# A change to a kernel

A Trainium2 kernel in raw Bass. Each change is traced through the code before it is run; then its result is given, and at the end why.

## The inputs

From the reference program:

~~~python
kernel_name = 'mk_gnn_resnorm_d1_gnn_r64_184bc8'
_drawn_inputs = setup_inputs
def setup_inputs(seed: int=0):
    np.random.seed(seed)
    _w = jnp.asarray
    def _rec_inputs():
        import jax
        import jax.numpy as jnp
        _gk = jax.random.key(seed)
        x = -0.0003713 + 1 * jax.random.normal(jax.random.fold_in(_gk, 1), (50000, 256), jnp.float32)
        src = jax.random.randint(jax.random.fold_in(_gk, 2), (25000,), 0, 50000, jnp.int32)
        dst = jnp.minimum((50000 * jax.random.uniform(jax.random.fold_in(_gk, 3), (25000,)) ** 2.0).astype(jnp.int32), 49999)
        _o = jnp.argsort(dst, stable=True)
        src = src[_o]
        dst = dst[_o]
        return (x, src, dst)
    x, src, dst = _rec_inputs()
    def _L0_gnn_setup():
        import jax, jax.numpy as jnp
        import numpy as np
        N = 50000
        E = 500000
        D = 256
        key = jax.random.key(seed)
        ks = jax.random.split(key, 12)
        s = 0.02
        x = jax.random.normal(ks[0], (N, D), dtype=jnp.float32)
        edge_index = jax.random.randint(ks[1], (2, E), 0, N, dtype=jnp.int64)
        W1 = jax.random.normal(ks[2], (D, 2 * D), dtype=jnp.float32) * s
        b1 = jax.random.normal(ks[3], (D,), dtype=jnp.float32) * s
        W2 = jax.random.normal(ks[4], (D, D), dtype=jnp.float32) * s
        b2 = jax.random.normal(ks[5], (D,), dtype=jnp.float32) * s
        w_ih = jax.random.normal(ks[6], (3 * D, D), dtype=jnp.float32) * s
        w_hh = jax.random.normal(ks[7], (3 * D, D), dtype=jnp.float32) * s
        b_ih = jax.random.normal(ks[8], (3 * D,), dtype=jnp.float32) * s
        b_hh = jax.random.normal(ks[9], (3 * D,), dtype=jnp.float32) * s
        gamma = jnp.ones((D,), dtype=jnp.float32)
        beta = jnp.zeros((D,), dtype=jnp.float32)
        return {'x': x, 'edge_index': edge_index, 'W1': W1, 'b1': b1, 'W2': W2, 'b2': b2, 'w_ih': w_ih, 'w_hh': w_hh, 'b_ih': b_ih, 'b_hh': b_hh, 'gamma': gamma, 'beta': beta}
    _L0_gnn_all = _L0_gnn_setup()
    _L0_gnn_in = {k: v for k, v in _L0_gnn_all.items() if k in ('W1', 'b1', 'W2', 'b2', 'w_ih', 'w_hh', 'b_ih', 'b_hh', 'gamma', 'beta')}
    del _L0_gnn_all
    return {'x': x, 'src': src, 'dst': dst, 'L0_gnn_W1': _L0_gnn_in['W1'], 'L0_gnn_b1': _L0_gnn_in['b1'], 'L0_gnn_W2': _L0_gnn_in['W2'], 'L0_gnn_b2': _L0_gnn_in['b2'], 'L0_gnn_w_ih': _L0_gnn_in['w_ih'], 'L0_gnn_w_hh': _L0_gnn_in['w_hh'], 'L0_gnn_b_ih': _L0_gnn_in['b_ih'], 'L0_gnn_b_hh': _L0_gnn_in['b_hh'], 'L0_gnn_gamma': _L0_gnn_in['gamma'], 'L0_gnn_beta': _L0_gnn_in['beta']}
def setup_inputs(seed=0):
    import zlib
    import numpy as np
    out = dict(_drawn_inputs(seed))
    spreads = {'L0_gnn_gamma': (1.0, 0.2), 'L0_gnn_beta': (0.0, 0.1)}
    factors = {'L0_gnn_W1': 7.12,
     'L0_gnn_b1': 8.0,
     'L0_gnn_W2': 6.92,
     'L0_gnn_b2': 8.0,
     'L0_gnn_w_ih': 6.696,
     'L0_gnn_b_ih': 5.35,
     'L0_gnn_b_hh': 8.0}
    for name, (base, spread) in spreads.items():
        noise = np.random.default_rng([zlib.crc32(name.encode()), seed]).standard_normal(out[name].shape)
        drawn = base * np.exp(spread * noise) if base else spread * noise
        out[name] = jnp.asarray(drawn.astype(out[name].dtype))
    for name, factor in factors.items():
        out[name] = (out[name] * factor).astype(out[name].dtype)
    return out
~~~

## The kernel

This version passes the check below. Parts that the changes do not touch are left out, as marked.

~~~python
from contextlib import ExitStack
import numpy as np
import concourse.bass as bass
from concourse import mybir
P = 128
D = 256
KC = D // P
G3 = 3 * D
NODES = 50000
EDGES = 25000
BLOCKS = 392
PAIRS = BLOCKS // 2
NODES_PAD = BLOCKS * P
TILES = 196
EDGES_PAD = TILES * P
QUAD = 4
SPAN = QUAD * P
LAG = 2 * QUAD
QU = 4
TURNS = PAIRS // QU
XE = 4
EU = 4
LOC = G3
HALF = G3 + 4
ROW = 2 * HALF
SLOTS = P - 2
# ... lines 27 to 29 left out
T_LOW = 8
CODE_EXP = 127 + 10 - 24
EPS_LN = 1e-5
EPS_CNT = 1e-8
C_IDENT, C_LOWER, C_UPTO, C_IOTA = 0, P, 2 * P, 3 * P
# ... lines 35 to 52 left out
def gnn_layer(nc, x, xt, src, dst, w1t, b1, w2, b2, wiht, whht, bih, bhh, gamma, beta, consts, out):
    f32, f32r, i32 = mybir.dt.float32, mybir.dt.float32r, mybir.dt.int32
# ... lines 55 to 57 left out
    with ctx:
        def sb(name, shape, dt=f32, until=ctx):
            return until.enter_context(nc.sbuf_tensor(name, shape, dt))
        def sem(name):
            return ctx.enter_context(nc.semaphore(name))
# ... lines 63 to 66 left out
        counts = nc.dram_tensor("counts", [2, BLOCKS * P], f32, kind="Internal").ap()
        cst = sb("cst", [P, C_ALL])
        ident = cst[:, C_IDENT:C_IDENT + P]
# ... lines 70 to 73 left out
        srci, dsti = sb("srci", [P, TILES], i32), sb("dsti", [P, TILES], i32)
        blkf, locf, ranks = (sb(n, [P, TILES]) for n in ("blkf", "locf", "ranks"))
        slot_row = sb("slot_row", [P, BLOCKS], i32)
        slot_used = sb("slot_used", [P, BLOCKS])
        rcount = sb("rcount", [P, BLOCKS])
        whh = sb("whh", [P, KC, G3])
        bias_hn = sb("bias_hn", [P, D], f32r)
# ... lines 81 to 86 stand in the diff
        levels = sb("levels", [1, 1], i32)
        early = ExitStack()
        before, put = sb("before", [P, ROW], f32r, until=early), sb("put", [P, ROW], f32r, until=early)
        total = sb("total", [P, 2, G3], until=early)
        bias_c, bias_gate = sb("bias_c", [P, G3], until=early), sb("bias_gate", [P, G3], until=early)
        edges_of, at_least_1 = sb("edges_of", [P, BLOCKS], until=early), sb("at_least_1", [P, BLOCKS], until=early)
        count_rows = sb("count_rows", [P, 4, 2, P], until=early)
# ... lines 94 to 104 stand in the diff
        rank = sb("rank", [P, 2], until=early)
        picked = sb("picked", [P, BLOCKS], fp16, until=early)
        setup = ExitStack()
        stage = sb("stage", [P, 2 * KC, D], until=setup)
# ... lines 109 to 129 stand in the diff
        uu, yy = sb("uu", [P, QU, 2 * D]), sb("yy", [P, QU, 2 * D])
        pn = [ctx.enter_context(nc.psum_tensor(f"banks{i}", [P, 2, 2, 512], f32)) for i in range(2)]
        pe_t, p_cum = pn[0][:, 0, 0, :], pn[0][:, 0, 1, :]
        p_tab, p_cnt = pn[0][:, 1, 0, :], pn[0][:, 1, 1, :]
        p_hid, p_g = pn[1][:, 0, :, :], pn[1][:, 1, :, :]
        ld_e, ld_c, ld_w1, ld_w = sem("ld_e"), sem("ld_c"), sem("ld_w1"), sem("ld_w")
        idx_ready, w1_hi, w1_ready = sem("idx_ready"), sem("w1_hi"), sem("w1_ready")
        b2_ready, wc_mm, wc_hi, wc_lo = sem("b2_ready"), sem("wc_mm"), sem("wc_hi"), sem("wc_lo")
        rb_mm, rb_cp, rb_step, rb_ready = sem("rb_mm"), sem("rb_cp"), sem("rb_step"), sem("rb_ready")
        cn_ready, cn_mm, cn_cp, cn_put = sem("cn_ready"), sem("cn_mm"), sem("cn_cp"), sem("cn_put")
        idx_now = sem("idx_now")
        got_src, got_dst, e_stored = sems("got_src", XE), sems("got_dst", XE), sems("e_stored", EU)
        e_xt, e_hi, e_lo = sem("e_xt"), sem("e_hi"), sem("e_lo")
        e_hid, e_sil, e_sh, e_sl = sems("e_hid", KC), sems("e_sil", KC), sems("e_sh", KC), sems("e_sl", KC)
        e_g, e_gh, e_gl, e_loc = sems("e_g", 2), sems("e_gh", 2), sems("e_gl", 2), sem("e_loc")
        e_oh, e_cum, e_rank, e_one, e_tab = (sem(n) for n in ("e_oh", "e_cum", "e_rank", "e_one", "e_tab"))
        pool_passed, dve_passed, sp_passed = sem("pool_passed"), sem("dve_passed"), sem("sp_passed")
        t_step, tab_ready, rc_step, rc_ready = sem("t_step"), sem("tab_ready"), sem("rc_step"), sem("rc_ready")
        node_const, mg_zero = sem("node_const"), sem("mg_zero")
        lv_top, lv_row, lv_ready = sem("lv_top"), sem("lv_row"), sem("lv_ready")
        v_init, v_cn = sem("v_init"), sem("v_cn")
        v_zero, v_oh, v_tab, v_step, v_rows = (sem(n) for n in ("v_zero", "v_oh", "v_tab", "v_step", "v_rows"))
# ... lines 152 to 157 left out
        S = {n: sem(n) for n in names}
        def need(eng, s, value):
            if not isinstance(value, int) or value > 0:
                eng.wait_ge(s, value)
        def need_apart(eng, passed, s, value):
            need(eng, s, value)
            eng.sem_inc(passed)
# ... lines 165 to 168 left out
        def quad(g, u):
            return g * 2 + u // QUAD
        def has_tile(g, u):
            return not isinstance(g, int) or 0 <= slot(g, u) < TILES
        def has_quad(g, u):
# ... lines 174 to 187 stand in the diff
            return q // 2 + 1 if isinstance(q, int) else (q - u) // 2 + u // 2 + 1
        def node_turns(eng, parts, first, last):
            def step(q, u):
                for part, lag in parts:
                    if not isinstance(q, int) or 0 <= q + lag < PAIRS:
                        part(q + lag, (u + lag) % QU)
            head = QU * (-(min(lag for _, lag in parts) // QU) + 1)
            tail = PAIRS - QU * -(-max(lag for _, lag in parts) // QU)
            for q in range(first, head):
                step(q, q % QU)
            with eng.Fori(head // QU, tail // QU) as g:
                for u in range(QU):
                    step(g * QU + u, u)
            for q in range(tail, PAIRS + last):
                step(q, q % QU)
        block = ctx.enter_context(nc.Block())
        W_LOADS = 12
# ... lines 205 to 210 stand in the diff
            sp.dma_start(dsti[:, :], dst.rearrange("(p t) -> p t", p=P)).then_inc(ld_e, 16)
# ... lines 212 to 228 stand in the diff
            def store_messages(g, u):
                g, u = ago(g, u, LAG)
                if has_tile(g, u):
                    t = slot(g, u)
                    sp.wait_ge(e_gl[0], t + 1)
                    sp.wait_ge(e_gl[1], t + 1)
                    sp.wait_ge(e_loc, t + 1)
# ... lines 236 to 254 stand in the diff
                        sp.dma_start(sums[h][bass.ds(q * P, P), :], put[:, :].bitcast(f32)).then_inc(v_put, 16)
                        need_apart(sp, sp_passed, v_put, q * 32 + (16 * h + 16))
                sp.wait_ge(cn_put, 32 * len(CHUNKS))
                with sp.Fori(0, n_levels) as lv:
                    with sp.Fori(0, PAIRS) as q:
                        for h in range(2):
                            n = lv * BLOCKS + q * 2 + h
                            sp.dma_start(before[:, :].bitcast(f32), sums[h][bass.ds(q * P, P), :]).then_inc(v_prev, 16)
                            need_apart(sp, sp_passed, v_add, n + 1)
                            sp.dma_start(sums[h][bass.ds(q * P, P), :], put[:, :].bitcast(f32)).then_inc(v_put, 16)
# ... lines 265 to 287 left out
        def gather(dst_tile, table, rows, done, bound=None):
# ... lines 289 to 293 left out
        def _(pool):
            last_row = pool.to_reg(EDGES_PAD - 1)
            pool.wait_ge(ld_e, 32)
            def gather_edges(t0, turn_no, side):
# ... lines 298 to 300 left out
                nc.gpsimd.tensor_copy(src_now[:, side, :], srci[:, bass.ds(t0, XE)]).then_inc(idx_now, 1)
                nc.gpsimd.tensor_copy(dst_now[:, side, :], dsti[:, bass.ds(t0, XE)]).then_inc(idx_now, 1)
                pool.wait_ge(idx_now, 2 * turn_no + 2)
                for u in range(XE):
                    need_apart(pool, pool_passed, e_xt, t0 + (u - XE + 1))
                    gather(xsrc[:, u, :], src_now[:, side, u:u + 1], x, got_src[u])
                    gather(xdst[:, u, :], dst_now[:, side, u:u + 1], x, got_dst[u])
            E_TURNS = TILES // XE
            gather_edges(0, 0, 0)
            nc.gpsimd.memset(halves[:, :], -0.5).then_inc(node_const, 1)
# ... lines 311 to 320 stand in the diff
                    nc.gpsimd.tensor_copy(rows_now[:, 2 * u:2 * u + 4], slot_row[:, bass.ds(2 * q, 4)])\
                        .then_inc(idx_now, 1)
                    pool.wait_ge(idx_now, 2 * E_TURNS + duo(q, u))
                def gather_rows(q, u):
                    if u % 2 == 0 and not summed:
                        copy_rows(q, u)
                    for h in range(2):
                        to = mg[:, u, h, :].bitcast(f32)
                        need_apart(pool, pool_passed, S[f"n_sg{h}"], q - QU + 1)
                        if summed:
                            nc.gpsimd.dma_start(to, sums[h][bass.ds(q * P, P), :])\
                                .then_inc(got_m[2 * u + h], 16)
# ... lines 333 to 339 stand in the diff
                        .then_inc(S["n_xb"], 1)
                def inv_std1(q, u):
                    if u % 2 == 1:
                        pool.wait_ge(S["n_v1"], duo(q, u))
                        need(pool, S["n_u"], q - QU + 1)
# ... lines 345 to 347 left out
                            in1=halves[:, :], op=ALU.pow).then_inc(S["n_r1"], 1)
                def inv_std2(q, u):
                    pool.wait_ge(S["n_v2"], q + 1)
# ... lines 351 to 357 stand in the diff
            with pool.If(n_levels > 1):
                with pool.Fori(0, n_levels) as lv:
                    with pool.Fori(0, BLOCKS) as b:
                        n = lv * BLOCKS + b
                        pool.wait_ge(v_rows, lv + 1)
# ... lines 363 to 367 left out
                pool.wait_ge(tab_ready, 2)
# ... lines 369 to 372 left out
        def _(act):
# ... lines 374 to 392 left out
            def edge_message_hi(g, u, part):
                t = slot(g, u)
                n0, n1 = ((0, 2 * D), (2 * D, G3))[part]
# ... lines 396 to 398 left out
            def edge_slot(g, u):
# ... lines 400 to 407 left out
            for n in range(QUAD):
                edge_slot(0, n)
            for i in range(KC):
                act.wait_ge(wc_mm, i + 1)
                for c, (n0, n1) in enumerate(((0, 2 * D), (2 * D, G3))):
                    nc.scalar.activation(wsh[:, i, n0:n1], (p_hid, p_g)[i][:, c, 0:n1 - n0], ACT.Copy).then_inc(wc_hi, 1)
# ... lines 414 to 424 stand in the diff
                nc.scalar.activation(rz[:, u % 2, h, :], pn[u % 2][:, h, 0, :], ACT.Sigmoid).then_inc(S[f"n_rz{h}"], 1)
            def gates0(q, u):
                gates(q, u, 0)
# ... lines 428 to 435 left out
            def tanh(q, u):
                act.wait_ge(S["n_npre"], q + 1)
                need(act, S["n_xn"], q - 1)
                nc.scalar.activation(nt[:, u % 2, :], npre[:, u % 2, :], ACT.Tanh).then_inc(S["n_tanh"], 1)
            def last_norm(q, u):
                act.wait_ge(S["n_nmr"], q + 1)
                need(act, n_stored[u], 16 * nth(q, u))
                for h in range(2):
                    last = nc.scalar.activation(yy[:, u, h * D:(h + 1) * D], uu[:, u, h * D:(h + 1) * D],
                                                ACT.Identity, bias=nmr[:, u, h:h + 1], scale=rs2[:, u, h:h + 1])
                last.then_inc(S["n_y"], 1)
            def squares(q, u):
                act.wait_ge(S["n_nm2"], q + 1)
                need(act, S["n_v2"], q - QU + 1)
                need(act, n_stored[u], 16 * nth(q, u))
                for h in range(2):
# ... lines 452 to 461 stand in the diff
        def _(dve):
            dve.wait_ge(ld_e, 32)
            dve.wait_ge(ld_c, 16)
# ... lines 465 to 468 left out
            nc.vector.tensor_copy(blocks[:, :], cst[:, C_BLOCK:C_BLOCK + BLOCKS]).then_inc(idx_ready, 1)
            nc.vector.tensor_scalar(iota1[:, :], cst[:, C_IOTA:C_IOTA + P], 1.0, None, ALU.add).then_inc(idx_ready, 1)
            nc.vector.tensor_scalar(pairi[:, :], srci[:, :], 8, None, ALU.arith_shift_right).then_inc(idx_ready, 1)
            nc.vector.tensor_scalar(parity[:, :], srci[:, :], 1, None, ALU.bitwise_and).then_inc(idx_ready, 1)
            nc.vector.tensor_scalar(place[:, :], srci[:, :], 1, None, ALU.arith_shift_right).then_inc(idx_ready, 1)
            nc.vector.memset(ones[:, :].bitcast(f32), 1.0).then_inc(idx_ready, 1)
            nc.vector.memset(ranks[:, :], 0.0).then_inc(idx_ready, 1)
# ... lines 476 to 480 left out
            nc.vector.scalar_tensor_tensor(out=blkf[:, :], in0=pairf[:, :], scalar=2.0, in1=parityf[:, :],
                                           op0=ALU.mult, op1=ALU.add).then_inc(idx_ready, 1)
            nc.vector.tensor_scalar(locf[:, :], loci[:, :], 1.0, None, ALU.add).then_inc(idx_ready, 1)
            dve.wait_ge(idx_ready, N_IDX)
# ... lines 485 to 494 stand in the diff
                dve.wait_ge(e_hi, t + 1)
                need(dve, e_hid[1], k - 1)
                nc.vector.tensor_tensor(el[at], pe_t.rearrange("p (c e) -> p c e", c=2 * KC), eh[at].bitcast(f32),
                                        ALU.subtract).then_inc(e_lo, 1)
            def edge_block(g, u):
                t = slot(g, u)
                need(dve, e_tab, t - 1)
# ... lines 502 to 528 left out
            def edge_message_lo(g, u, part):
                t = slot(g, u)
                n0, n1 = ((0, 2 * D), (2 * D, G3))[part]
# ... lines 532 to 537 left out
            def edge_slot(g, u):
# ... lines 539 to 545 left out
                if u % 2 == 1 and has_quad(*ago(g, u, QUAD)):
# ... lines 547 to 549 left out
                    edge_local(g, u)
                    edge_message_lo(g, u, 0)
                    edge_message_lo(g, u, 1)
# ... lines 553 to 589 stand in the diff
                nc.vector.tensor_scalar(low, code, 13, T_LOW - 1, ALU.arith_shift_right, ALU.bitwise_and)\
# ... lines 591 to 628 stand in the diff
                nc.vector.memset(put[:, :].bitcast(f32), 0.0).then_inc(v_zero, 1)
                dve.wait_ge(v_zero, 1)
                nc.vector.tensor_copy(put[:, LOC:LOC + 1], cst[:, C_PART:C_PART + 1]).then_inc(v_zero, 1)
                dve.wait_ge(v_cn, 1)
                for r in range(2):
                    for c in range(len(CHUNKS)):
                        last = nc.vector.tensor_scalar(count_rows[:, c, r, :], cst[:, C_IOTA:C_IOTA + P], float(SLOTS + r),
                                                       None, ALU.is_equal)
                    last.then_inc(v_zero, 1)
                def first_sums(b, stored):
# ... lines 639 to 646 left out
                    nc.vector.tensor_copy(put[:, 0:G3], total[:, 1, :]).then_inc(v_acc, 1)
                    dve.wait_ge(v_acc, b * 3 + 3)
                    nc.vector.tensor_tensor(put[:, HALF:HALF + G3], total[:, 1, :], put[:, 0:G3].bitcast(f32),
                                            ALU.subtract).then_inc(v_init, 1)
# ... lines 651 to 653 left out
                with dve.Fori(0, n_levels) as lv:
                    with dve.Fori(0, TILES) as t:
                        dve.wait_ge(v_tab, lv * TILES + t + 1)
                        nc.vector.tensor_scalar(ohb[:, 0, :], blocks[:, :], blkf[:, bass.ds(t, 1)], None,
                                                ALU.is_equal).then_inc(v_oh, 1)
                        nc.vector.tensor_scalar(oha[:, 0, :], slots[:, :], ranks[:, bass.ds(t, 1)],
# ... lines 660 to 666 stand in the diff
                        n = lv * BLOCKS + b
                        dve.wait_ge(v_got, n * 16 + 16)
                        nc.vector.tensor_scalar(oh[:, 0, 0, :], iota1[:, :], mg[:, 0, 0, LOC:LOC + 1].bitcast(f32),
                                                slot_used[:, bass.ds(b, 1)], ALU.is_equal, ALU.mult)\
# ... lines 671 to 676 left out
                        dve.wait_ge(v_acc, n * 3 + (3 * BLOCKS + 1))
# ... lines 678 to 686 left out
            def one_hot(q, u):
                for h in range(2):
                    need(dve, S[f"n_sg{h}"], q - QU + 1)
                    dve.wait_ge(got_m[2 * u + h], 16 * (nth(q, u) + 1))
                    last = nc.vector.tensor_scalar(oh[0:SLOTS, u, h, :], iota1[0:SLOTS, :],
# ... lines 692 to 740 left out
            def var_eps2(q, u):
# ... lines 742 to 749 left out
            def stats1(q, u):
                dve.wait_ge(S["n_xn"], q + 1)
                for h in range(2):
                    last = nc.vector.bn_stats(st1[:, u, h, :], xn[:, u, h * D:(h + 1) * D])
                last.then_inc(S["n_s1"], 1)
            def aggregate1(q, u):
                need_apart(dve, dve_passed, S["n_s1"], q + 1)
                for h in range(2):
                    last = nc.vector.bn_aggr(ag1[:, u, h, :], st1[:, u, h, :])
                last.then_inc(S["n_a1"], 1)
            def var_eps1(q, u):
                if u % 2 == 1:
# ... lines 762 to 770 stand in the diff
                return nc.tensor.matmul(out_, lhsT, rhs, start=start, stop=stop, skip_group_check=skip)
            pe.wait_ge(ld_c, 16)
            pe.wait_ge(idx_ready, N_IDX)
            def edge_transpose(g, u):
                t, nth_ = slot(g, u), quad(g, u) + 1
                pe.wait_ge(got_src[u % XE], 16 * nth_)
                pe.wait_ge(got_dst[u % XE], 16 * nth_)
                need(pe, e_lo, t)
                for c in range(2 * KC):
                    tile = (xsrc if c < KC else xdst)[:, u % XE, (c % KC) * P:(c % KC + 1) * P]
                    last = nc.tensor.transpose(pe_t[:, c * P:(c + 1) * P], tile, ident)
                last.then_inc(e_xt, 1)
# ... lines 783 to 807 left out
            def edge_project(g, u):
# ... lines 809 to 812 left out
                for part, (n0, n1) in enumerate(((0, 2 * D), (2 * D, G3))):
                    need(pe, e_gl[part], t)
                    o = p_g[:, part, 0:n1 - n0]
                    for m in range(KC):
# ... lines 817 to 819 left out
                        last = mm(o, l, wsh[:, m, n0:n1], False, m == KC - 1, True)
                    last.then_inc(e_g[part], 1)
            def edge_slot(g, u):
# ... lines 823 to 832 left out
            for n in range(QUAD):
                edge_slot(0, n)
            pe.wait_ge(ld_w, 16 * W_LOADS)
            for i in range(KC):
                for c, (n0, n1) in enumerate(((0, 2 * D), (2 * D, G3))):
                    for o in range(KC):
                        last = mm((p_hid, p_g)[i][:, c, 0:n1 - n0], w2s[:, o, i * P:(i + 1) * P], wih[:, o, n0:n1],
# ... lines 840 to 873 stand in the diff
            with pe.If(n_levels > 1):
                pe.sem_inc(v_tab)
                pe.sem_inc(v_sum)
                with pe.Fori(0, n_levels) as lv:
                    def level_tile(t, first):
                        pe.wait_ge(v_oh, (lv * TILES + t) * 2 + 2)
                        mm(p_tab[:, 0:BLOCKS], oha[:, 0, :], ohb[:, 0, :], first, True, True).then_inc(v_tab, 1)
# ... lines 881 to 883 left out
                    with pe.Fori(0, BLOCKS) as b:
                        pe.wait_ge(v_one, lv * BLOCKS + b + 1)
# ... lines 886 to 910 left out
def kernel(x, src, dst, L0_gnn_W1, L0_gnn_b1, L0_gnn_W2, L0_gnn_b2, L0_gnn_w_ih, L0_gnn_w_hh,
# ... lines 912 to 931 left out
    for name, a in ins.items():
        arrays[f"in_{name}"] = a
        args.append(nc.dram_tensor(f"in_{name}", a.shape, mybir.dt.from_np(a.dtype), kind="ExternalInput").ap())
    args.append(nc.dram_tensor("out_y", (NODES_PAD, D), mybir.dt.float32, kind="ExternalOutput").ap())
# ... lines 936 to 938 left out
~~~

## The check

Each version is built for the chip and then run in the instruction-level simulator with its race detector on. The run must end, and the outputs must be finite and agree with the reference within bounds. A version can fail by a data race, a semaphore race, a deadlock, NaN or inf, wrong values, a read of memory that it has not written, or a refusal by the build. The simulator fills memory that was never written with NaN and refuses most reads of bytes that still belong to an earlier tile. The race detector takes semaphore waits and drains, with what follows from them, as order. Queue order serves between TensorE's matmuls and transposes, except in the row-tile case below; on another engine it does not order a compute instruction's write after an earlier compute instruction's read, whatever the distance. It also counts as data races, when nothing orders them, two engines on one PSUM bank and 32-partition quadrant, reads included; two matmuls from different row tiles of one tiling mode into one bank and quadrant; and two Pool instructions in which different Q7 cores both read or both write the same 16 partitions, the cores being counted from each operand's start partition. A wait on an engine's compute instruction covers its earlier compute instructions. Most reads of SBUF or PSUM bytes last written under another tensor's name are refused, padding included.

## Change 1, to the kernel above

~~~diff
--- before.py
+++ after.py
@@ -81,6 +81,7 @@
         bias_rows = sb("bias_rows", [P, ROW], f32r)
         ones = sb("ones", [P, P], f32r)
         gammab, betab = sb("gammab", [P, D]), sb("betab", [P, 2 * D])
+        warm = sb("warm", [P, 1])
         rows_now = sb("rows_now", [P, 2 * QU], i32)
         halves = sb("halves", [P, 4])
         top, levf, levi = sb("top", [P, 1]), sb("levf", [1, 1]), sb("levi", [1, 1], i32)
@@ -94,11 +95,11 @@
         slot_bits, slot_parts = sb("slot_bits", [P, 3, BLOCKS], i32, until=early), sb("slot_parts", [P, 4, BLOCKS], until=early)
         eh, el = (sb(n, [P, 2, 2 * KC, SPAN], f32r, until=early) for n in ("eh", "el"))
         sil = sb("sil", [P, KC, SPAN], until=early)
+        w1h, w1l = (sb(n, [P, 2 * KC, D], f32r, until=early) for n in ("w1h", "w1l"))
+        xsrc, xdst = (sb(n, [P, XE, D], until=early) for n in ("xsrc", "xdst"))
         silh, sill = (sb(n, [P, 2, KC, SPAN], f32r, until=early) for n in ("silh", "sill"))
-        w1h, w1l = (sb(n, [P, 2 * KC, D], f32r, until=early) for n in ("w1h", "w1l"))
         wsh, wsl = sb("wsh", [P, KC, G3], f32r, until=early), sb("wsl", [P, KC, G3], f32r, until=early)
         b1s = sb("b1s", [P, KC], until=early)
-        xsrc, xdst = (sb(n, [P, XE, D], until=early) for n in ("xsrc", "xdst"))
         src_now, dst_now = sb("src_now", [P, 2, XE], i32, until=early), sb("dst_now", [P, 2, XE], i32, until=early)
         ohb, oha = sb("ohb", [P, 2, BLOCKS], fp16, until=early), sb("oha", [P, 2, P], fp16, until=early)
         ohl = sb("ohl", [P, 2, P], fp16, until=early)
@@ -109,21 +110,19 @@
         w2s, b2s = sb("w2s", [P, KC, D], until=setup), sb("b2s", [P, KC], until=setup)
         b2b = sb("b2b", [P, KC, P], until=setup)
         wih = sb("wih", [P, KC, G3], until=setup)
-        brow = sb("brow", [1, 6 * D], until=setup)
         parity, place, pairi, loci = (sb(n, [P, TILES], i32, until=setup) for n in ("parity", "place", "pairi", "loci"))
         pairf, parityf = sb("pairf", [P, TILES], until=setup), sb("parityf", [P, TILES], until=setup)
-        b_hi, b_lo = sb("b_hi", [P, D], f32r, until=setup), sb("b_lo", [P, D], until=setup)
-        c_hi, c_lo = sb("c_hi", [P, G3], f32r, until=setup), sb("c_lo", [P, G3], until=setup)
         setup.close()
         msg = sb("msg", [P, EU, ROW], f32r, until=early)
         early.close()
         xs, xts = sb("xs", [P, QU, 2 * D]), sb("xts", [P, QU, 2 * D])
         xb, xn = sb("xb", [P, QU, 2 * D]), sb("xn", [P, QU, 2 * D])
+        nt, diff, zd = (sb(n, [P, 2, 2 * D]) for n in ("nt", "diff", "zd"))
         mg = sb("mg", [P, QU, 2, ROW], f32r)
         oh = sb("oh", [P, QU, 2, P], f32r)
         rz = sb("rz", [P, 2, 2, 2 * D])
         rhn, npre = sb("rhn", [P, 2, 2, D]), sb("npre", [P, 2, 2 * D])
-        nt, diff, zd, tg = (sb(n, [P, 2, 2 * D]) for n in ("nt", "diff", "zd", "tg"))
+        tg = sb("tg", [P, 2, 2 * D])
         st1, ag1 = sb("st1", [P, QU, 2, 6]), sb("ag1", [P, QU, 2, 2])
         usum, nm2, sq2 = (sb(n, [P, QU, 2]) for n in ("usum", "nm2", "sq2"))
         ve1, ve2, rs1, rs2, nmr = (sb(n, [P, QU, 2]) for n in ("ve1", "ve2", "rs1", "rs2", "nmr"))
@@ -174,14 +173,18 @@
             return not isinstance(g, int) or 0 <= quad(g, u) < TILES // QUAD
         EDGE_SLOTS = TILES + LAG
         EDGE_HEAD = 12
-        def edge_slots(eng, part, first=0):
+        def edge_slots(eng, part, first=0, also=None):
             for n in range(first, EDGE_HEAD):
                 part(n // 8, n % 8)
+                if also is not None:
+                    also(n)
             with eng.Fori(1, TILES // 8 - 1) as g:
                 for v in range(8):
                     part(g + (4 + v) // 8, (4 + v) % 8)
             for n in range(TILES - 8, EDGE_SLOTS):
                 part(n // 8, n % 8)
+                if also is not None:
+                    also(n)
         def nth(q, u):
             return (q if isinstance(q, int) else q - u) // QU + (0 if isinstance(q, int) else u // QU)
         def duo(q, u):
@@ -205,6 +208,10 @@
         N_IDX = 16
         RB_STEPS = 9
         CHUNKS = ((0, P), (P, 2 * P), (2 * P, 3 * P), (3 * P, BLOCKS))
+        def store_counts(eng, c):
+            b0, b1 = CHUNKS[c]
+            eng.dma_start(counts[:, b0 * P:b1 * P].rearrange("r (b l) -> b r l", l=P),
+                          count_rows[0:b1 - b0, c, :, :]).then_inc(cn_put, 16)
         @block.sync
         def _(sp):
             sp.dma_start(srci[:, :], src.rearrange("(p t) -> p t", p=P)).then_inc(ld_e, 16)
@@ -212,17 +219,16 @@
             sp.dma_start(cst[:, :], consts).then_inc(ld_c, 16)
             sp.dma_start(stage[:, :, :], w1t.rearrange("(k p) n -> p k n", p=P)).then_inc(ld_w1, 16)
             row = "(a n) -> a n"
-            more = [(wih[:, :, :], wiht.rearrange("(k p) n -> p k n", p=P)),
-                    (w2s[:, :, :], w2.rearrange("(k p) n -> p k n", p=P)),
-                    (brow[:, 0:3 * D], bih.rearrange(row, a=1)),
-                    (brow[:, 3 * D:6 * D], bhh.rearrange(row, a=1)),
+            more = [(b2s[:, k:k + 1], b2[k * P:(k + 1) * P].rearrange("(p a) -> p a", a=1)) for k in range(KC)]
+            more += [(b1s[:, k:k + 1], b1[k * P:(k + 1) * P].rearrange("(p a) -> p a", a=1)) for k in range(KC)]
+            more += [(w2s[:, :, :], w2.rearrange("(k p) n -> p k n", p=P)),
+                    (wih[:, :, :], wiht.rearrange("(k p) n -> p k n", p=P)),
                     (whh[:, :, :], whht.rearrange("(k p) n -> p k n", p=P)),
+                    (bias_gate[:, :], bih.rearrange(row, a=1).to_broadcast([P, G3])),
+                    (total[:, 0, :], bhh.rearrange(row, a=1).to_broadcast([P, G3])),
                     (gammab[:, :], gamma.rearrange(row, a=1).to_broadcast([P, D])),
                     (betab[:, 0:D], beta.rearrange(row, a=1).to_broadcast([P, D])),
                     (betab[:, D:2 * D], beta.rearrange(row, a=1).to_broadcast([P, D]))]
-            for k in range(KC):
-                more.append((b2s[:, k:k + 1], b2[k * P:(k + 1) * P].rearrange("(p a) -> p a", a=1)))
-                more.append((b1s[:, k:k + 1], b1[k * P:(k + 1) * P].rearrange("(p a) -> p a", a=1)))
             for a, b in more:
                 sp.dma_start(a, b).then_inc(ld_w, 16)
             assert len(more) == W_LOADS
@@ -236,19 +242,14 @@
                     sp.dma_start(messages[bass.ds(t * P, P), :], msg[:, u % EU, :].bitcast(f32))\
                         .then_inc(e_stored[u % EU], 16)
             edge_slots(sp, store_messages)
-            def store_counts():
-                for c, (b0, b1) in enumerate(CHUNKS):
-                    sp.dma_start(counts[:, b0 * P:b1 * P].rearrange("r (b l) -> b r l", l=P),
-                                 count_rows[0:b1 - b0, c, :, :]).then_inc(cn_put, 16)
-            sp.wait_ge(cn_cp, 2)
-            store_counts()
             sp.wait_ge(lv_ready, 1)
             n_levels = sp.value_load(levels[0:1, 0:1], min_val=1, max_val=MAX_LEVELS)
             with sp.If(n_levels > 1):
                 sp.wait_ge(cn_put, 16 * len(CHUNKS))
                 sp.sem_inc(v_cn)
                 sp.wait_ge(v_zero, 4)
-                store_counts()
+                for c in range(len(CHUNKS)):
+                    store_counts(sp, c)
                 with sp.Fori(0, PAIRS) as q:
                     for h in range(2):
                         sp.wait_ge(v_init, q * 2 + (h + 1))
@@ -311,10 +312,17 @@
             with pool.Fori(0, E_TURNS // 2) as g:
                 for side in range(2):
                     gather_edges((g * 2 + (side + 1)) * XE, g * 2 + (side + 1), (side + 1) % 2)
+            pool.wait_ge(rb_ready, 2)
+            for m in range(KC):
+                pool.wait_ge(e_hid[m], TILES // QUAD)
+                pool.wait_ge(e_sl[m], TILES // QUAD)
+            for u in range(QU // 2, QU):
+                for h in range(2):
+                    nc.gpsimd.tensor_copy(mg[:, u, h, :], bias_rows[:, :].bitcast(f32)).then_inc(mg_zero, 1)
+            pool.wait_ge(tab_ready, 1)
+            pool.wait_ge(mg_zero, 2 * QU)
             for u in range(EU):
                 pool.wait_ge(e_stored[u], 16 * (TILES // EU))
-            pool.wait_ge(tab_ready, 1)
-            pool.wait_ge(mg_zero, 2 * QU)
             def node_stage(summed):
                 def copy_rows(q, u):
                     need(pool, S["n_oh"], q - QU + 2)
@@ -333,7 +341,7 @@
                         else:
                             gather(to, rows_now[:, 2 * u + h:2 * u + h + 1], messages, got_m[2 * u + h], last_row)
                 def add_beta(q, u):
-                    pool.wait_ge(S["n_rz1"], min(q + 2, PAIRS) if isinstance(q, int) else q + 2)
+                    pool.wait_ge(S["n_a1"], min(q + 2, PAIRS) if isinstance(q, int) else q + 2)
                     need(pool, S["n_u"], q - QU + 1)
                     pool.wait_ge(got_x[u], 16 * (nth(q, u) + 1))
                     nc.gpsimd.tensor_tensor(out=xb[:, u, :], in0=xs[:, u, :], in1=betab[:, :], op=ALU.add)\
@@ -351,7 +359,7 @@
                     need(pool, S["n_y"], q - QU + 1)
                     nc.gpsimd.tensor_tensor(out=rs2[:, u, :], in0=ve2[:, u, :], in1=halves[:, 0:2], op=ALU.pow)\
                         .then_inc(S["n_r2"], 1)
-                node_turns(pool, ((add_beta, -2), (gather_rows, 4), (inv_std1, -2), (inv_std2, -5)), first=-4, last=5)
+                node_turns(pool, ((gather_rows, 4), (inv_std1, -2), (inv_std2, -5), (add_beta, -2)), first=-4, last=5)
             pool.wait_ge(ld_w, 16 * W_LOADS)
             pool.wait_ge(lv_ready, 1)
             n_levels = pool.value_load(levels[0:1, 0:1], min_val=1, max_val=MAX_LEVELS)
@@ -414,11 +422,27 @@
             act.wait_ge(rb_mm, 1)
             nc.scalar.activation(bias_c[:, 0:2 * D], p_hid[:, 0, :], ACT.Copy).then_inc(rb_cp, 1)
             nc.scalar.activation(bias_c[:, 2 * D:G3], p_hid[:, 1, 0:D], ACT.Copy).then_inc(rb_cp, 1)
-            nc.scalar.activation(bias_gate[:, 0:2 * D], p_g[:, 0, :], ACT.Copy).then_inc(rb_cp, 1)
-            nc.scalar.activation(bias_gate[:, 2 * D:G3], p_g[:, 1, 0:D], ACT.Copy).then_inc(rb_cp, 1)
-            nc.scalar.activation(b_hi[:, :], p_g[:, 1, D:2 * D], ACT.Copy).then_inc(rb_cp, 1)
-            act.wait_ge(rb_ready, 1)
-            edge_slots(act, edge_slot, first=QUAD)
+            def tail(n):
+                if n == TILES + 4:
+                    act.wait_ge(rb_ready, 2)
+                    for m in range(KC):
+                        act.wait_ge(e_hid[m], TILES // QUAD)
+                        act.wait_ge(e_sl[m], TILES // QUAD)
+                if n >= TILES + 4:
+                    k = n - TILES - 4
+                    nc.scalar.activation(mg[:, k // 2, k % 2, :], bias_rows[:, :].bitcast(f32), ACT.Copy).then_inc(mg_zero, 1)
+                if n == TILES + 5:
+                    for r, bank in enumerate((p_cnt, p_tab)):
+                        act.wait_ge(cn_mm, r + 1)
+                        nc.scalar.activation(count_rows[:, :, r, :], bank.rearrange("p (c l) -> p c l", l=P), ACT.Copy)\
+                            .then_inc(cn_cp, 1)
+                if n == TILES + 6:
+                    act.wait_ge(cn_cp, 2)
+                    for c in range(len(CHUNKS)):
+                        store_counts(act, c)
+            edge_slots(act, edge_slot, first=QUAD, also=tail)
+            act.wait_ge(ld_c, 16)
+            nc.scalar.activation(warm[:, :], ident[:, 0:1], ACT.Sigmoid)
             def gates(q, u, h):
                 act.wait_ge(S[f"n_g{h}"], q + 1)
                 need(act, S["n_zd"], q - 1)
@@ -452,10 +476,6 @@
                     last = nc.scalar.activation(yy[:, u, h * D:(h + 1) * D], uu[:, u, h * D:(h + 1) * D], ACT.Square,
                                                 bias=nm2[:, u, h:h + 1], accum_out=sq2[:, u, h:h + 1])
                 last.then_inc(S["n_sq2"], 1)
-            for r in range(2):
-                act.wait_ge(cn_mm, r + 1)
-                nc.scalar.activation(count_rows[:, :, r, :], p_hid[:, r, :].rearrange("p (c l) -> p c l", l=P), ACT.Copy)\
-                    .then_inc(cn_cp, 1)
             act.wait_ge(rc_ready, 1)
             node_turns(act, ((last_norm, -6), (tanh, -1), (gates0, 0), (mean_scale, 1), (squares, -4), (gates1, 0)), first=-1, last=7)
         @block.vector
@@ -485,10 +505,6 @@
             dve.wait_ge(w1_hi, 1)
             nc.vector.tensor_tensor(w1l[:, :, :], stage[:, :, :], w1h[:, :, :].bitcast(f32), ALU.subtract)\
                 .then_inc(w1_ready, 1)
-            dve.wait_ge(ld_w, 16 * W_LOADS)
-            for k in range(KC):
-                nc.vector.tensor_scalar(b2b[:, k, :], ones[:, :].bitcast(f32), b2s[:, k:k + 1], None, ALU.mult)\
-                    .then_inc(b2_ready, 1)
             def edge_lo(g, u):
                 t, k = slot(g, u), quad(g, u)
                 at = (slice(None), u // QUAD, slice(None), slice(u % QUAD * P, (u % QUAD + 1) * P))
@@ -553,37 +569,22 @@
             edge_block(0, 0)
             for n in range(QUAD):
                 edge_slot(0, n)
+            dve.wait_ge(ld_w, 16 * W_LOADS)
+            for k in range(KC):
+                nc.vector.tensor_scalar(b2b[:, k, :], ones[:, :].bitcast(f32), b2s[:, k:k + 1], None, ALU.mult)\
+                    .then_inc(b2_ready, 1)
             for i in range(KC):
                 for c, (n0, n1) in enumerate(((0, 2 * D), (2 * D, G3))):
                     dve.wait_ge(wc_hi, 2 * i + c + 1)
                     nc.vector.tensor_tensor(wsl[:, i, n0:n1], (p_hid, p_g)[i][:, c, 0:n1 - n0],
                                             wsh[:, i, n0:n1].bitcast(f32), ALU.subtract).then_inc(wc_lo, 1)
-            dve.wait_ge(rb_cp, 5)
-            nc.vector.memset(bias_rows[:, :].bitcast(f32), 0.0).then_inc(rb_step, 1)
-            nc.vector.tensor_tensor(b_lo[:, :], p_g[:, 1, D:2 * D], b_hi[:, :].bitcast(f32), ALU.subtract).then_inc(rb_step, 1)
-            nc.vector.tensor_scalar(c_lo[:, :], bias_c[:, :], ident[:, SLOTS:SLOTS + 1], None, ALU.mult).then_inc(rb_step, 1)
-            dve.wait_ge(rb_step, 3)
-            nc.vector.tensor_scalar(b_lo[:, :], b_lo[:, :], ident[:, 1:2], None, ALU.mult).then_inc(rb_step, 1)
-            nc.vector.scalar_tensor_tensor(out=c_lo[:, :], in0=bias_gate[:, :], scalar=ident[:, P - 1:P], in1=c_lo[:, :],
-                                           op0=ALU.mult, op1=ALU.add).then_inc(rb_step, 1)
-            dve.wait_ge(rb_step, 5)
-            nc.vector.scalar_tensor_tensor(out=bias_hn[:, :], in0=b_hi[:, :].bitcast(f32), scalar=ident[:, 0:1],
-                                           in1=b_lo[:, :], op0=ALU.mult, op1=ALU.add).then_inc(rb_step, 1)
-            nc.vector.tensor_copy(c_hi[:, :], c_lo[:, :]).then_inc(rb_step, 1)
-            dve.wait_ge(rb_step, 7)
-            nc.vector.tensor_copy(bias_rows[:, 0:G3], c_hi[:, :].bitcast(f32)).then_inc(rb_step, 1)
-            nc.vector.tensor_tensor(bias_rows[:, HALF:HALF + G3], c_lo[:, :], c_hi[:, :].bitcast(f32), ALU.subtract)\
-                .then_inc(rb_step, 1)
-            dve.wait_ge(rb_step, RB_STEPS)
-            nc.vector.memset(b_lo[:, :], 0.0).then_inc(rb_ready, 1)
             nc.vector.memset(msg[:, :, LOC:HALF].bitcast(f32), 0.0).then_inc(node_const, 1)
             nc.vector.memset(msg[:, :, HALF + G3:ROW].bitcast(f32), 0.0).then_inc(node_const, 1)
             dve.wait_ge(node_const, 3)
-            edge_slots(dve, edge_slot, first=QUAD)
-            def make_table(step, n, done):
-                code = p_tab[:, 0:BLOCKS].bitcast(i32)
-                high, low, place_ = (slot_bits[:, k, :] for k in range(3))
-                empty, first, row, summed = (slot_parts[:, k, :] for k in range(4))
+            code = p_tab[:, 0:BLOCKS].bitcast(i32)
+            high, low, place_ = (slot_bits[:, k, :] for k in range(3))
+            empty, first_row, row, summed = (slot_parts[:, k, :] for k in range(4))
+            def table_fields(step):
                 nc.vector.tensor_scalar(slot_used[:, :], p_tab[:, 0:BLOCKS], 0.0, None, ALU.is_gt).then_inc(step, 1)
                 nc.vector.tensor_scalar(empty, p_tab[:, 0:BLOCKS], 0.0, EMPTY, ALU.is_equal, ALU.mult).then_inc(step, 1)
                 nc.vector.tensor_scalar(high, code, 23, None, ALU.arith_shift_right).then_inc(step, 1)
@@ -591,38 +592,74 @@
                     .then_inc(step, 1)
                 nc.vector.tensor_scalar(place_, code, 16, P - 1, ALU.arith_shift_right, ALU.bitwise_and)\
                     .then_inc(step, 1)
+            def table_rows(step, n, done):
                 dve.wait_ge(step, n + 5)
-                nc.vector.tensor_scalar(first, high, float(-CODE_EXP), float(T_LOW * P), ALU.add, ALU.mult)\
+                nc.vector.tensor_scalar(first_row, high, float(-CODE_EXP), float(T_LOW * P), ALU.add, ALU.mult)\
                     .then_inc(step, 1)
                 nc.vector.scalar_tensor_tensor(out=row, in0=low, scalar=float(P), in1=place_,
                                                op0=ALU.mult, op1=ALU.add).then_inc(step, 1)
                 dve.wait_ge(step, n + 7)
-                nc.vector.tensor_tensor(summed, first, row, ALU.add).then_inc(step, 1)
+                nc.vector.tensor_tensor(summed, first_row, row, ALU.add).then_inc(step, 1)
                 dve.wait_ge(step, n + 8)
                 nc.vector.tensor_tensor(slot_row[:, :], summed, empty, ALU.add).then_inc(done, 1)
             TABLE_STEPS = 8
-            dve.wait_ge(e_one, 3 * TILES)
-            nc.vector.reduce_max(top[:, :], ranks[:, :], axis=mybir.AxisListType.X).then_inc(lv_top, 1)
-            dve.wait_ge(e_tab, TILES)
-            make_table(t_step, 0, tab_ready)
-            nc.vector.tensor_copy(edges_of[:, :], p_cnt[:, 0:BLOCKS]).then_inc(cn_ready, 1)
-            nc.vector.tensor_scalar(at_least_1[:, :], p_cnt[:, 0:BLOCKS], 1.0, None, ALU.max).then_inc(cn_ready, 1)
-            dve.wait_ge(cn_ready, 2)
-            nc.vector.tensor_scalar(rcount[:, :], at_least_1[:, :], EPS_CNT, None, ALU.add).then_inc(rc_step, 1)
-            dve.wait_ge(lv_row, 1)
-            nc.vector.reduce_max(levf[:, :], p_cum[0:1, 0:P], axis=mybir.AxisListType.X).then_inc(lv_top, 1)
-            dve.wait_ge(lv_top, 2)
-            nc.vector.tensor_scalar(levi[:, :], levf[:, :], 521.0, 65536.0, ALU.mult, ALU.add).then_inc(lv_top, 1)
-            dve.wait_ge(lv_top, 3)
-            nc.vector.tensor_scalar(levels[:, :], levi[:, :], 16, None, ALU.arith_shift_right).then_inc(lv_ready, 1)
-            dve.wait_ge(rc_step, 1)
-            nc.vector.reciprocal(rcount[:, :], rcount[:, :]).then_inc(rc_ready, 1)
-            dve.wait_ge(e_g[1], TILES)
-            for u in range(EU):
-                dve.wait_ge(e_stored[u], 16 * (TILES // EU))
-            for u in range(QU):
-                for h in range(2):
-                    nc.vector.tensor_copy(mg[:, u, h, :], bias_rows[:, :].bitcast(f32)).then_inc(mg_zero, 1)
+            hn_all, c_lo, c_hi = total[:, 0, 2 * D:G3], total[:, 1, :], put[:, 0:G3]
+            b_hi, b_lo = before[:, 0:D], before[:, D:2 * D].bitcast(f32)
+            def bias_step(n):
+                if n == QUAD:
+                    nc.vector.memset(bias_rows[:, :].bitcast(f32), 0.0).then_inc(rb_step, 1)
+                    nc.vector.tensor_copy(b_hi, hn_all).then_inc(rb_step, 1)
+                if n == QUAD + 1:
+                    nc.vector.tensor_tensor(bias_gate[:, 0:2 * D], bias_gate[:, 0:2 * D], total[:, 0, 0:2 * D], ALU.add)\
+                        .then_inc(rb_step, 1)
+                    dve.wait_ge(rb_step, 2)
+                    nc.vector.tensor_tensor(b_lo, hn_all, b_hi.bitcast(f32), ALU.subtract).then_inc(rb_step, 1)
+                if n == QUAD + 2:
+                    dve.wait_ge(rb_cp, 2)
+                    nc.vector.tensor_scalar(c_lo, bias_c[:, :], ident[:, SLOTS:SLOTS + 1], None, ALU.mult).then_inc(rb_step, 1)
+                    dve.wait_ge(rb_step, 4)
+                    nc.vector.tensor_scalar(b_lo, b_lo, ident[:, 1:2], None, ALU.mult).then_inc(rb_step, 1)
+                if n == QUAD + 3:
+                    dve.wait_ge(rb_step, 6)
+                    nc.vector.scalar_tensor_tensor(out=c_lo, in0=bias_gate[:, :], scalar=ident[:, P - 1:P], in1=c_lo,
+                                                   op0=ALU.mult, op1=ALU.add).then_inc(rb_step, 1)
+                    nc.vector.scalar_tensor_tensor(out=bias_hn[:, :], in0=b_hi.bitcast(f32), scalar=ident[:, 0:1],
+                                                   in1=b_lo, op0=ALU.mult, op1=ALU.add).then_inc(rb_ready, 1)
+                if n == QUAD + 4:
+                    dve.wait_ge(rb_step, 7)
+                    nc.vector.tensor_copy(c_hi, c_lo).then_inc(rb_step, 1)
+                if n == QUAD + 5:
+                    dve.wait_ge(rb_step, 8)
+                    nc.vector.tensor_copy(bias_rows[:, 0:G3], c_hi.bitcast(f32)).then_inc(rb_step, 1)
+                if n == QUAD + 6:
+                    dve.wait_ge(rb_step, 9)
+                    nc.vector.tensor_tensor(bias_rows[:, HALF:HALF + G3], c_lo, c_hi.bitcast(f32), ALU.subtract)\
+                        .then_inc(rb_ready, 1)
+            def tail(n):
+                bias_step(n)
+                if n == TILES + 1:
+                    dve.wait_ge(e_one, 3 * TILES)
+                    nc.vector.reduce_max(top[:, :], ranks[:, :], axis=mybir.AxisListType.X).then_inc(lv_top, 1)
+                    dve.wait_ge(e_tab, TILES)
+                    nc.vector.tensor_copy(edges_of[:, :], p_cnt[:, 0:BLOCKS]).then_inc(cn_ready, 1)
+                    nc.vector.tensor_scalar(at_least_1[:, :], p_cnt[:, 0:BLOCKS], 1.0, None, ALU.max).then_inc(cn_ready, 1)
+                if n == TILES + 2:
+                    table_fields(t_step)
+                if n == TILES + 3:
+                    table_rows(t_step, 0, tab_ready)
+                if n == TILES + 4:
+                    dve.wait_ge(cn_ready, 2)
+                    nc.vector.tensor_scalar(rcount[:, :], at_least_1[:, :], EPS_CNT, None, ALU.add).then_inc(rc_step, 1)
+                    dve.wait_ge(lv_row, 1)
+                    nc.vector.reduce_max(levf[:, :], p_cum[0:1, 0:P], axis=mybir.AxisListType.X).then_inc(lv_top, 1)
+                    dve.wait_ge(lv_top, 2)
+                    nc.vector.tensor_scalar(levi[:, :], levf[:, :], 521.0, 65536.0, ALU.mult, ALU.add).then_inc(lv_top, 1)
+                    dve.wait_ge(lv_top, 3)
+                    nc.vector.tensor_scalar(levels[:, :], levi[:, :], 16, None, ALU.arith_shift_right).then_inc(lv_ready, 1)
+                if n == TILES + 5:
+                    dve.wait_ge(rc_step, 1)
+                    nc.vector.reciprocal(rcount[:, :], rcount[:, :]).then_inc(rc_ready, 1)
+            edge_slots(dve, edge_slot, first=QUAD, also=tail)
             dve.wait_ge(lv_ready, 1)
             n_levels = dve.value_load(levels[0:1, 0:1], min_val=1, max_val=MAX_LEVELS)
             with dve.If(n_levels > 1):
@@ -660,7 +697,8 @@
                                                 cst[:, bass.ds(C_CODE + t, 1)], ALU.is_equal, ALU.mult)\
                             .then_inc(v_oh, 1)
                     dve.wait_ge(v_tab, lv * TILES + TILES + 1)
-                    make_table(v_step, lv * (TABLE_STEPS + 1), v_rows)
+                    table_fields(v_step)
+                    table_rows(v_step, lv * (TABLE_STEPS + 1), v_rows)
                     nc.vector.tensor_scalar(ranks[:, :], ranks[:, :], float(-SLOTS), None, ALU.add).then_inc(v_step, 1)
                     need_apart(dve, dve_passed, v_step, (lv + 1) * (TABLE_STEPS + 1))
                     with dve.Fori(0, BLOCKS) as b:
@@ -762,9 +800,9 @@
                     dve.wait_ge(S["n_a1"], q + 1)
                     nc.vector.tensor_scalar(ve1[:, u - 1:u + 1, :], ag1[:, u - 1:u + 1, :, 1], EPS_LN, None, ALU.add)\
                         .then_inc(S["n_v1"], 1)
-            node_turns(dve, ((gated_h, -1), (n_input, -1), (var_eps2, -5), (residual, -4), (one_hot, 3), (minus_mean, -4),
+            node_turns(dve, ((gated_h, -1), (n_input, -1), (var_eps2, -5), (residual, -4), (one_hot, 2), (minus_mean, -4),
                              (subtract_n, -1), (z_diff, -1), (x_new, -1), (scale_gamma, -3), (stats1, -1), (shift, -5),
-                             (aggregate1, -1), (var_eps1, -1)), first=-3, last=5)
+                             (aggregate1, -1), (var_eps1, -1)), first=-2, last=5)
         @block.tensor
         def _(pe):
             def mm(out_, lhsT, rhs, start, stop, skip=False):
@@ -840,34 +878,36 @@
                                   o == 0, o == KC - 1)
                 last.then_inc(wc_mm, 1)
             pe.wait_ge(b2_ready, KC)
-            one = ones[0:1, :].bitcast(f32)
-            pe.wait_ge(wc_lo, 4)
+            pe.wait_ge(wc_lo, 2)
             for c, (n0, n1) in enumerate(((0, 2 * D), (2 * D, G3))):
                 for o in range(KC):
-                    mm(p_hid[:, c, 0:n1 - n0], b2b[:, o, :], wih[:, o, n0:n1], o == 0, o == KC - 1)
-            mm(p_g[:, 0, :], one, brow[:, 0:2 * D], True, False)
-            mm(p_g[:, 0, :], one, brow[:, 3 * D:5 * D], False, True)
-            mm(p_g[:, 1, 0:D], one, brow[:, 2 * D:3 * D], True, True)
-            mm(p_g[:, 1, D:2 * D], one, brow[:, 5 * D:6 * D], True, True).then_inc(rb_mm, 1)
+                    last = mm(p_hid[:, c, 0:n1 - n0], b2b[:, o, :], wih[:, o, n0:n1], o == 0, o == KC - 1)
+            last.then_inc(rb_mm, 1)
             pe.wait_ge(w1_ready, 1)
-            pe.wait_ge(rb_ready, 1)
-            edge_slots(pe, edge_slot, first=QUAD)
+            pe.wait_ge(rb_cp, 2)
+            pe.wait_ge(wc_lo, 4)
+            def tail(n):
+                if n == TILES + 3:
+                    pe.wait_ge(lv_top, 1)
+                    mm(p_cum[0:1, 0:P], top[:, :], ident, True, True).then_inc(lv_row, 1)
+                if n == TILES + 4:
+                    pe.wait_ge(cn_ready, 2)
+                    pe.wait_ge(tab_ready, 1)
+                    for of, bank in ((edges_of, p_cnt), (at_least_1, p_tab)):
+                        for c, (b0, b1) in enumerate(CHUNKS):
+                            last = nc.tensor.transpose(bank[0:b1 - b0, c * P:(c + 1) * P], of[:, b0:b1], ident)
+                        last.then_inc(cn_mm, 1)
+            edge_slots(pe, edge_slot, first=QUAD, also=tail)
+            pe.wait_ge(rb_ready, 2)
             def segment_products(h, set_, one_hots, rows):
                 for part, (n0, n1) in enumerate(((0, 2 * D), (2 * D, G3))):
                     o = set_[:, h, part, 0:n1 - n0]
                     mm(o, one_hots, rows[:, n0:n1], True, False, True)
                     last = mm(o, one_hots, rows[:, HALF + n0:HALF + n1], False, True, True)
                 return last
-            pe.wait_ge(cn_ready, 2)
-            pe.wait_ge(e_sh[1], TILES // QUAD)
-            for r, of in enumerate((edges_of, at_least_1)):
-                for c, (b0, b1) in enumerate(CHUNKS):
-                    last = nc.tensor.transpose(p_hid[0:b1 - b0, r, c * P:(c + 1) * P], of[:, b0:b1], ident)
-                last.then_inc(cn_mm, 1)
-            pe.wait_ge(lv_top, 1)
-            mm(p_cum[0:1, 0:P], top[:, :], ident, True, True).then_inc(lv_row, 1)
             pe.wait_ge(lv_ready, 1)
             pe.wait_ge(rc_ready, 1)
+            pe.wait_ge(cn_cp, 2)
             for part in range(2):
                 pe.wait_ge(e_gl[part], TILES)
             n_levels = pe.value_load(levels[0:1, 0:1], min_val=1, max_val=MAX_LEVELS)
~~~

### Trace

**Step 1. The hunks in order.**
1. New `warm` [P,1].
2. `w1h, w1l, xsrc, xdst` move ahead of `silh, sill` in the early region.
3. `brow`, `b_hi`, `b_lo`, `c_hi`, `c_lo` leave the setup region. `nt, diff, zd` move ahead of `mg`.
4. `edge_slots` gains `also`, called in the unrolled head and tail.
5. `store_counts` takes an engine and a chunk.
6. The loads are reordered; `bih` and `bhh` are broadcast into `bias_gate` and `total[:, 0, :]`.
7. SP loses its first count stores.
8. Pool fills `mg` for u = 2, 3; `add_beta` waits on `n_a1`.
9. ACT gets a `tail`: fills `mg` for u = 0, 1, copies counts from `p_cnt`/`p_tab`, issues their stores, and warms Sigmoid.
10. DVE moves `b2b`, drops the bias chain before the `msg` memsets, and spreads bias and table work through a `tail`; `one_hot` lag becomes 2.
11. PE waits `wc_lo` 2 instead of 4, computes only the `p_hid` bias product, and moves the count transposes to `p_cnt`/`p_tab`.

**Step 2. Load count.** `more` has 2 + 2 + 2 + 1 + 2 + 3 = 12 entries, equal to `W_LOADS`. Closed by `assert len(more) == W_LOADS`.

**Step 3. `mg` over the early buffers.** Offsets in bytes from the start of `early`: before 0, put 6176, total 12352, bias_c 18496, bias_gate 21568, edges_of 24640, at_least_1 26208, count_rows 27776, slot_bits 31872, slot_parts 36576, eh 42848, el 59232, sil 75616, w1h 79712, w1l 83808, xsrc 87904, xdst 92000, silh 96096.
The node side: xs 0, xts 8192, xb 16384, xn 24576, nt 32768, diff 36864, zd 40960, mg 45056 to 94464.
So `mg` lies on eh, el, sil, w1h, w1l, xsrc and part of xdst. Is each finished when ACT and Pool fill it? Both wait `e_hid[m]` and `e_sl[m]` at `TILES // QUAD` = 49. The hidden products are the last consumers of eh, el and w1; transposes precede them on PE; `sil` is last read for `sill`, counted by `e_sl`. The named waits cover these readers.

**Step 4. Fills and counts of `mg_zero`.** ACT at n = 200..203 gives k = 0..3, that is u = 0, 1 with h = 0, 1. Pool adds four for u = 2, 3. The total is 8 and `pool.wait_ge(mg_zero, 2 * QU)` asks 8.

**Step 5. Tail deadlock.** DVE n = 197 raises `lv_top` to 1 after `e_tab`. PE n = 199 waits that and posts `lv_row`; DVE n = 200 waits `lv_row`. PE n = 200 waits `cn_ready` 2 (DVE 197) and `tab_ready` 1 (DVE 199). ACT n = 201 waits `cn_mm`. Each named wait points to an equal or earlier slot. The PE slot body that posts the last `e_tab` is left out, so that link cannot be confirmed from print.

**Step 6. The `msg` memsets: which waits went with the removed block?** The old DVE order was the four `wc_lo` subtractions, `dve.wait_ge(rb_cp, 5)`, the bias chain, then `nc.vector.memset(msg[:, :, LOC:HALF]...)`. `rb_cp` came from ACT after `act.wait_ge(rb_mm, 1)`, so the memsets followed the bias products on PE. The new DVE order is the subtractions, then the memsets at once. `dve.wait_ge(rb_cp, 2)` now stands in `bias_step` at n = QUAD + 2, later.

**Step 7. Do those memsets touch anything PE still reads?** `msg` is allocated after `setup.close()`, so it begins where `stage` began. From that point: stage 0 to 4096, w2s 4096 to 6144, b2s 8 bytes from 6144, b2b 1024 bytes, wih 6144 bytes. `wih` therefore covers 7176 to 13320, or 7200 to 13344 if b2s is padded to 32.
One `msg` slot is ROW × 4 = 6176 bytes. The first memset covers columns 768 to 771 (bytes 3072 to 3088 in each slot), the second columns 1540 to 1543 (6160 to 6176). For slot 1 these are 9248 to 9264 and 12336 to 12352. Both lie inside `wih` under either placement: (9248 − 7176)/4 = 518, in the k = 0 row, and 12336 gives 1290, in the k = 1 row, column 522.

**Step 8. Is the PE read ordered before that write?** PE runs `pe.wait_ge(b2_ready, KC)`, `pe.wait_ge(wc_lo, 2)`, then four `mm(p_hid[:, c, 0:n1 - n0], b2b[:, o, :], wih[:, o, n0:n1], ...)`, the last raising `rb_mm`. The c = 1 products read `wih` columns 512 to 767, which include 518 and 522.
DVE reaches the memset after `wc_hi` 4. That proves the combined-weight products (`wc_mm` 2) are done, and nothing about the later bias products. The next DVE wait, `node_const` 3, comes after the memsets and counts them with a Pool memset of `halves`. Neither it nor `ld_w`, awaited before, follows `rb_mm`.
PE may start once `wc_lo` is 2, while DVE has two subtractions left before its memset; the PE read and the DVE write share bytes with no wait between them in either direction. The Trainium skill's overview says engines run in parallel and synchronise only through semaphores. This is a write-after-read data race, and a write landing early would also put zeros into `wih` for the bias.

**Step 9. Count banks in the ACT tail.** PE writes `bank[0:b1 - b0, c * P:(c + 1) * P]`; chunk 3 spans 384 to 392, so it fills 8 partitions of columns 384 to 511. ACT copies all 128 partitions of all 512 columns. The printed write `mm(p_tab[:, 0:BLOCKS], ...)`, in the later level loop, stops at column 392; if the earlier writes of these banks do too, columns 392 to 511 on partitions 8 to 127 are unwritten. The old bank, `p_hid`, held 512-wide hidden products. The Trainium skill's PSUM page says `first_mm` clears bits, not data, so it writes nothing there. Some PE lines are left out, so this second suspicion is strong rather than proved. It lies at slot 201, long after step 8.

**Step 10. Remaining places.** `warm` is written by one ACT instruction after `ld_c` and read nowhere. `bias_gate` and `total` are read by DVE after `ld_w` 192. `b_lo` and `c_lo` steps follow `rb_step` values 2, 4, 6, 7, 8, 9, matching the increments issued. ACT writes `bias_c` from `p_hid` after `rb_mm`, and PE waits `rb_cp` 2 before reusing `p_hid`.

**Step 11. Weighing.** The unordered pair of step 8 depends on no data and no left-out line, and is met before the main edge loop. The unwritten PSUM read of step 9 comes much later. The forecast is that the race detector reports DVE's `msg` memset against PE's read of `wih`.

Verdict before the run: it fails with a data race (chance of passing: 4 in 100).

### Result

The version read memory that it had not written, or went out of bounds.

~~~text
RuntimeError: Attempt to read data for sbuf tensor wih (id: 67) accessed memory that's potentially conflicting with
  - msg (line 60, 
~~~

## Trying a fix

Steps 6 to 8 found this fault. The message's reader is `wih (id: 67)`, still needed by PE's bias products; `msg` is the tensor whose memset took its bytes. The `line 60` belongs to `msg` in the message, which is cut there. The repair here is to order both memsets after `rb_mm`. Step 9's partial bank is mended too.

~~~diff
--- before.py
+++ after.py
@@ -435,6 +435,8 @@
                     for r, bank in enumerate((p_cnt, p_tab)):
                         act.wait_ge(cn_mm, r + 1)
-                        nc.scalar.activation(count_rows[:, :, r, :], bank.rearrange("p (c l) -> p c l", l=P), ACT.Copy)\
-                            .then_inc(cn_cp, 1)
+                        nc.scalar.activation(count_rows[:, 0:3, r, :], bank[:, 0:3 * P].rearrange("p (c l) -> p c l", l=P),
+                                             ACT.Copy)
+                        nc.scalar.activation(count_rows[0:BLOCKS - 3 * P, 3, r, :], bank[0:BLOCKS - 3 * P, 3 * P:4 * P],
+                                             ACT.Copy).then_inc(cn_cp, 1)
                 if n == TILES + 6:
                     act.wait_ge(cn_cp, 2)
@@ -579,4 +581,5 @@
                     nc.vector.tensor_tensor(wsl[:, i, n0:n1], (p_hid, p_g)[i][:, c, 0:n1 - n0],
                                             wsh[:, i, n0:n1].bitcast(f32), ALU.subtract).then_inc(wc_lo, 1)
+            dve.wait_ge(rb_mm, 1)
             nc.vector.memset(msg[:, :, LOC:HALF].bitcast(f32), 0.0).then_inc(node_const, 1)
             nc.vector.memset(msg[:, :, HALF + G3:ROW].bitcast(f32), 0.0).then_inc(node_const, 1)
~~~

`rb_mm` follows PE's last reads of `wih` and `b2b`, and PE's `b2_ready` wait also covers DVE's read of `stage`. PE needs only `wc_lo` 2, already issued by DVE, so no cycle arises. The split count copy reads only transposed data, fills all that `store_counts` sends, and keeps `cn_cp` at 2. The risk left is a hidden reuse or wait error in the new node layout or the reordered turns, some of whose lines are left out. Chance of passing: 77 in 100.

The patched version passed the check.

The pass confirms the patch with both hunks in; it was not run on a chip. No run tested the count copy alone, so its need is unproven. The added wait cures the fault. It gives up the overlap of DVE's memsets with the bias products, and of any part of DVE's next slots that did not already wait for them; ACT waits for `rb_mm` before its own slot 4 in either version. "PE needs only `wc_lo` 2" is false: PE also waits `pe.wait_ge(b2_ready, KC)`. DVE issues those increments earlier too, so no cycle arises.

## Why change 1 failed

The check's rule decides it: most reads of bytes last written under another tensor's name are refused, this one included. In this run a memset landed before the read. Two groups of products read `wih` in the printed code. `wc_hi` reaching 4 puts the combined-weight products before the memsets, so the read refused is one of the bias products.

The old kernel was protected by `dve.wait_ge(rb_cp, 5)`, which follows `rb_mm`. The Trainium skill's TensorE page says matmuls complete in order, so the increment on the last bias matmul covers the others. A chip could be harmed (not run): zeros landing first would give a wrong bias.

The trace in hindsight. Steps 6 to 8 reached the right pair. Step 11 went wrong: "the race detector reports DVE's `msg` memset against PE's read of `wih`". It assumed that the read came first, or that the detector would speak before any other check. Step 8 had itself noted that "a write landing early would also put zeros into `wih`". DVE had two subtractions left, while PE had to finish the c = 0 products before reaching column 518, so that order was plausible, though the print does not fix it.

Step 7 was incomplete: without padding, slot 0's second memset, bytes 6160 to 6176, also falls in `b2b`, at 6152 to 7176. The same wait orders it. Step 5 misread one order: at n = 197 DVE raises `lv_top` after `dve.wait_ge(e_one, 3 * TILES)` and before `dve.wait_ge(e_tab, TILES)`, not after `e_tab`; this has no bearing on the fault.

Step 9's suspected second fault was not reached in the failing run. The patched version does not have it: `count_rows[0:BLOCKS - 3 * P, 3, r, :]` takes only the 8 partitions of the last chunk that the transposes write. Whether the wider copy would have failed was not shown.

To carry over. When a removed block held the only wait between a reader of one tensor and a writer of another on the same bytes, ask which access lands first: if the new tensor's write can precede the old tensor's read, the checker may refuse that read by name rather than report a race.
